# A change to a kernel

A Trainium2 kernel in raw Bass. Each change is traced through the code before it is run; then its result is given, and at the end why.

## The inputs

From the reference program:

~~~python
kernel_name = 'mk_vit_tower_postln_d2_tok_img256_r4_8ef08d'
~~~

The reference program's inputs, by name, type and shape:

~~~text
x: float32 [64, 1, 84, 84]
L0_tok_W: float32 [7, 64]
L0_tok_b: float32 [64]
L0_attn_Q: float32 [64, 64]
L0_attn_K: float32 [64, 64]
L0_attn_V: float32 [64, 64]
L0_ffn_Wr: float32 [64, 8]
L0_ffn_br: float32 [8]
L0_ffn_W1: float32 [8, 64, 64]
L0_ffn_b1: float32 [8, 64]
L0_ffn_g1: float32 [8, 64]
L0_ffn_be1: float32 [8, 64]
L0_ffn_m1: float32 [8, 64]
L0_ffn_v1: float32 [8, 64]
L0_ffn_W2: float32 [8, 64, 64]
L0_ffn_b2: float32 [8, 64]
L0_ffn_g2: float32 [8, 64]
L0_ffn_be2: float32 [8, 64]
L0_ffn_m2: float32 [8, 64]
L0_ffn_v2: float32 [8, 64]
L0_ffn_Wo: float32 [8, 64, 64]
L0_ffn_bo: float32 [8, 64]
L1_attn_E: float32 [64, 256]
L1_attn_Dx: float32 [256, 64]
L1_attn_Dy: float32 [256, 64]
L1_ffn_W_gat: float32 [64, 16]
L1_ffn_att_src: float32 [4, 4]
L1_ffn_att_dst: float32 [4, 4]
L1_ffn_b_gat: float32 [16]
L1_ffn_ln_gamma: float32 [16]
L1_ffn_ln_beta: float32 [16]
L1_ffn_W1: float32 [4, 64, 128]
L1_ffn_b1: float32 [4, 128]
L1_ffn_W2: float32 [4, 128, 64]
L1_ffn_b2: float32 [4, 64]
L1_ffn_edge_index: int32 [2, 262144]
~~~

## The kernel

This version passes the check below. Parts that the changes do not touch are left out, as marked.

~~~python
from contextlib import ExitStack
import numpy as np
import concourse.bass as bass
from concourse import mybir
ALU = mybir.AluOpType
ACT = mybir.ActivationFunctionType
F32 = mybir.dt.float32
BF16 = mybir.dt.bfloat16
I32 = mybir.dt.int32
AX_X = mybir.AxisListType.X
B, IMG = 64, 84
T, D = 64, 64
NTOK = B * T
P = 128
NC = NTOK // P
TILE = 512
NT = NTOK // TILE
CPT = TILE // P
EXP0, NPAIR = 8, 4
NSTATE, NH2 = 256, 2
EXP1, HID1 = 4, 128
HEADS = 4
# ... lines 23 to 26 left out
FAR = NTOK - 1
# ... lines 28 to 39 left out
PART = 256
ROW = 24
# ... lines 42 to 61 left out
def shape_constants():
# ... lines 63 to 72 left out
    pick = np.zeros((EXP0, NPAIR, P))
# ... lines 74 to 88 left out
    def __init__(self, eng, sem, base=0):
        self.eng, self.sem, self.base, self.n = eng, sem, base, 0
    def then(self, ins):
        self.mark(ins)
        self.wait()
# ... lines 94 to 99 left out
    def mark(self, ins):
        ins.then_inc(self.sem, 1)
        self.n += 1
        return self.n
# ... lines 104 to 107 left out
    st = ExitStack()
    st.sb = lambda name, shape, dt=F32: st.enter_context(nc.sbuf_tensor(name, shape, dt))
    st.sem = lambda name: new_semaphore(nc, G, name)
    return st
def new_semaphore(nc, G, name):
    G.semaphores.append(nc.alloc_semaphore(name=name))
# ... lines 114 to 118 left out
    G.semaphores = []
LG = 4
LC = NC // LG
class LayerNorm:
    def __init__(self, st, name, x, out, sq, xc=None):
# ... lines 124 to 144 left out
    def normalise(self, dve):
        own = self.steps
        for g in range(LG):
            c = slice(g * LC, (g + 1) * LC)
            dve.wait_ge(self.squared, g + 1)
            dve.tensor_reduce(self.var[:, c], self.sq[:, c, :], AX_X, ALU.add).then_inc(self.var_ready, 1)
# ... lines 151 to 157 left out
    def scalar(self, act, eps):
        for g in range(LG):
            c = slice(g * LC, (g + 1) * LC)
            act.wait_ge(self.centred, g + 1)
            act.activation(self.sq[:, c, :], self.x[:, c, :], ACT.Square).then_inc(self.squared, 1)
        act.wait_ge(self.var_ready, LG)
        act.activation(self.var[:, :], self.var[:, :], ACT.Sqrt, bias=eps, scale=1.0 / D).then_inc(self.std_ready, 1)
class ToFeatures:
    def __init__(self, st, name, src, dst, ready, ready_per_group):
        self.src, self.dst, self.ready, self.per = src, dst, ready, ready_per_group
        self.turned = st.sem(name + "_turned")
        self.kept_act = st.sem(name + "_kept_by_act")
        self.kept_dve = st.sem(name + "_kept_by_dve")
    def tensor(self, pe, G):
        for k in range(NT):
            if self.per:
                pe.wait_ge(self.ready, k * CPT // LC + 1)
# ... lines 175 to 177 left out
    def scalar(self, act, G):
        for k in range(0, NT, 2):
            act.wait_ge(self.turned, k + 1)
            act.copy(self.dst[:, k * TILE:(k + 1) * TILE], G.bank[k][0:D, :]).then_inc(self.kept_act, 1)
    def vector(self, dve, G):
        for k in range(1, NT, 2):
            dve.wait_ge(self.turned, k + 1)
            dve.tensor_copy(self.dst[:, k * TILE:(k + 1) * TILE], G.bank[k][0:D, :]).then_inc(self.kept_dve, 1)
    def wait(self, eng):
        eng.wait_ge(self.kept_act, NT // 2)
        eng.wait_ge(self.kept_dve, NT // 2)
def tokens_and_counts(nc, G, A):
    with stage(nc, G) as st:
        X = st.sb("images", [IMG, B, IMG])
# ... lines 192 to 221 left out
        e_in, c_in, own = st.sem("edges_in"), st.sem("hist_consts_in"), st.sem("counts_dve_steps")
# ... lines 223 to 230 left out
        with nc.Block() as block:
            @block.sync
            def _(sp):
                sp.dma_start(e_i[:, 0, :], ev[0]).then_inc(e_in, 16)
                sp.dma_start(e_i[:, 1, :], ev[1]).then_inc(e_in, 16)
                sp.dma_start(rows[:, :], A["c_rows"]).then_inc(par_in, 16)
                for i in range(0, 4, 2):
                    sp.dma_start(X[:, 16 * i:16 * i + 16, :], xv[:, 16 * i:16 * i + 16, :]).then_inc(img_in[i], 16)
                sp.dma_start(par[:, :], A["c_hi_parity"]).then_inc(c_in, 16)
                sp.dma_start(half[:, :], A["c_hi_half"]).then_inc(c_in, 16)
                sp.dma_start(G.ident[:, :], A["c_ident"]).then_inc(c_in, 16)
            @block.scalar
            def _(act):
# ... lines 244 to 246 left out
                for i in range(1, 4, 2):
                    act.dma_start(X[:, 16 * i:16 * i + 16, :], xv[:, 16 * i:16 * i + 16, :]).then_inc(img_in[i], 16)
                act.wait_ge(e_in, 32)
                act.copy(srcf[:, :], e_i[:, 0, :]).then_inc(float_s, 1)
                act.copy(dstf[:, :], e_i[:, 1, :]).then_inc(float_s, 1)
                act.wait_ge(lo_ready, 1)
                act.copy(lo[:, :], e_i[:, 1, :]).then_inc(float_s, 1)
                act.wait_ge(key_ready, 1)
                act.activation(G.keys[:, CAND:CAND + EW], srcf[:, :], ACT.Copy, bias=-1.0).then_inc(float_s, 1)
                for k in range(4):
                    act.wait_ge(wj_mm, k + 1)
                    act.copy(Wj[:, 8 * k:8 * k + 8, :], G.bank[4 + k][0:IMG, :]).then_inc(wj_kept, 1)
# ... lines 259 to 319 left out
            def _(dve):
                o = Steps(dve, own)
                dve.memset(zero[:, :], 0.0).then_inc(zero_s, 1)
                dve.wait_ge(e_in, 32)
# ... lines 324 to 335 left out
                dve.tensor_reduce(near_n[:, :], tmp[:, :], AX_X, ALU.add).then_inc(near_s, 1)
# ... lines 337 to 388 left out
def attention0_and_sort(nc, G, A):
    with stage(nc, G) as st:
# ... lines 391 to 394 left out
        Z = st.sb("z", [D, NTOK])
        HV = st.sb("h_and_v", [P, NC, 2 * D])
        other = st.sb("other_image", [P, P])
        S = st.sb("scores", [P, NC, P])
# ... lines 399 to 408 left out
        s_mm, s_max, s_neg, s_exp = st.sem("scores_mm"), st.sem("scores_max"), st.sem("scores_neg"), st.sem("probs")
# ... lines 410 to 420 left out
        ones = st.sb("ones_bf", [P, P], BF16)
# ... lines 422 to 446 left out
        rank_mm, read_s, sum_mm = st.sem("rank_mm"), st.sem("ranks_read"), st.sem("totals_mm")
        idx_s, scat, free = st.sem("slot_index_ready"), st.sem("slots_written"), st.sem("slot_buffers_free")
        cnt_s, cmax_s, seen = st.sem("bin_counted"), st.sem("bin_max_ready"), st.sem("slot_index_seen")
        left_s, lmax_s, seen_pe, seen_dve = (st.sem("left_ready"), st.sem("left_max_ready"), st.sem("ranks_read_seen"),
# ... lines 451 to 454 left out
        with nc.Block() as block:
            @block.gpsimd
            def _(pool):
# ... lines 458 to 464 left out
                with pool.Fori(0, n) as b:
                    pool.wait_ge(idx_s, b + 1)
                    pool.sem_inc(seen, 1)
# ... lines 468 to 487 left out
            def _(pe):
# ... lines 489 to 491 left out
                for k in range(NT):
                    pe.matmul(G.bank[k][0:D, :], GT[:, :], G.hT[:, k * TILE:(k + 1) * TILE],
                              start=True, stop=True).then_inc(z_mm, 1)
# ... lines 495 to 512 stand in the diff
                for k in range(4):
                    pe.wait_ge(t_act, 2 * k + 2)
# ... lines 515 to 526 left out
                with pe.Fori(0, n) as b:
# ... lines 528 to 538 left out
                    def total_rounds(js):
                        for t in range(16 * js[0], 16 * js[-1] + 16):
                            pe.matmul(total, ones[:, :], hot[:, t, :], start=False, stop=True, skip_group_check=True)
# ... lines 542 to 550 left out
                    add(zero[:, :], zero[:, :]).then_inc(sum_mm, 1)
                tf.tensor(pe, G)
            @block.scalar
            def _(act):
                act.wait_ge(g_mm, 1)
                act.copy(GT[:, :], G.bank[0][0:D, 0:D]).then_inc(g_kept, 1)
                for k in range(NT):
                    act.wait_ge(z_mm, k + 1)
                    act.copy(Z[:, k * TILE:(k + 1) * TILE], G.bank[k][0:D, :]).then_inc(z_act, 1)
                for k in range(NT):
                    act.wait_ge(hv_mm, k + 1)
                    act.copy(HV[:, k * CPT:(k + 1) * CPT, :], G.bank[k][:, :]).then_inc(hv_act, 1)
                for k in range(NT):
                    act.wait_ge(s_neg, k + 1)
                    for c in range(k * CPT, (k + 1) * CPT):
                        act.activation(S[:, c, :], S[:, c, :], ACT.Exp, bias=nmax[:, c:c + 1],
                                       accum_out=rsum[:, c:c + 1]).then_inc(s_exp, 1)
                for k in range(NT):
                    act.wait_ge(t_mm, k + 1)
                    act.copy(ET[:, k * CPT:(k + 1) * CPT, :], G.bank[k][:, :]).then_inc(t_act, 1)
                ln.scalar(act, G.ln_eps[:, 0:1])
                tf.scalar(act, G)
            @block.vector
            def _(dve):
                dve.memset(none[:, :], -1.0).then_inc(none_s, 1)
                dve.memset(ones[:, :], 1.0)
# ... lines 577 to 599 left out
                for k in range(NT):
                    dve.wait_ge(s_mm, k + 1)
                    for i in range(CPT):
# ... lines 603 to 606 left out
                        ins.then_inc(s_max, 1)
                    dve.wait_ge(s_max, (k + 1) * CPT)
# ... lines 609 to 612 left out
                with dve.Fori(0, n) as b:
                    o = Steps(dve, own, b * PER)
                    def rounds_of(work):
# ... lines 616 to 618 left out
                        dve.sem_inc(seen_dve, 1)
                        for js in ASKED:
                            at, j = o.n, js[0]
                            with dve.If(m - b * RB > j):
# ... lines 623 to 625 left out
                                dve.sem_inc(seen_dve, 1)
# ... lines 627 to 629 left out
                    def sort_round(keys):
                        def work(j):
                            for h in range(2):
                                top = sk[:, 16 * j + 8 * h:16 * j + 8 * h + 8]
                                o.then(dve.max(top, keys))
                                dve.sem_inc(seen_dve, 1)
                                o.then(dve.match_replace(keys, top, keys, -1.0))
                                dve.sem_inc(seen_dve, 1)
# ... lines 638 to 641 left out
                    dve.sem_inc(seen_dve, 1)
# ... lines 643 to 653 left out
                    dve.wait_ge(sum_mm, b)
                    o.mark(dve.tensor_copy(bin_f[:, :], full_i[:, :]))
                    o.then(dve.tensor_copy(bin_b[:, :], full_i[:, :]))
                    dve.sem_inc(seen_dve, 1)
# ... lines 658 to 664 left out
                    dve.sem_inc(seen_dve, 1)
                    for js in ASKED:
                        here = o.n
                        with dve.If(m - b * RB > js[0]):
                            for j in js:
                                one_hots(j)
                            dve.sem_inc(seen_dve, 1)
# ... lines 672 to 692 left out
                    dve.sem_inc(seen_dve, 1)
# ... lines 694 to 709 left out
                dve.wait_ge(sum_mm, n)
# ... lines 711 to 724 left out
                dve.wait_ge(s_exp, NC)
# ... lines 726 to 734 left out
def experts0(nc, G, A):
    with stage(nc, G) as st:
# ... lines 737 to 742 left out
        ones = st.sb("e0_ones", [1, P])
        pick = st.sb("e0_pick", [EXP0, NPAIR, P])
# ... lines 745 to 760 left out
        w_in, zero_s, bn_in = st.sem("e0_weights_in"), st.sem("e0_zeroed"), st.sem("e0_bn_in")
# ... lines 762 to 773 left out
        with nc.Block() as block:
# ... lines 775 to 779 left out
            def _(sp):
                sp.dma_start(W1[:, :, :].rearrange("d q (e h) -> d (q e) h", e=2),
                             A["L0_ffn_W1"].rearrange("e d h -> d e h")).then_inc(w_in, 16)
                sp.dma_start(Wo[:, :, :], A["L0_ffn_Wo"].rearrange("(q e) h d -> (e h) q d", e=2)).then_inc(w_in, 16)
                sp.dma_start(bo[:, :], A["L0_ffn_bo"]).then_inc(w_in, 16)
                sp.dma_start(Wr[:, :], A["L0_ffn_Wr"]).then_inc(w_in, 16)
                sp.dma_start(br[:, :], A["L0_ffn_br"].rearrange("(o e) -> o e", o=1)).then_inc(w_in, 16)
                sp.dma_start(pick[:, :, :], A["c_pick"]).then_inc(w_in, 16)
# ... lines 788 to 794 left out
            def _(pe):
                pe.wait_ge(w_in, 96)
# ... lines 797 to 799 left out
                pe.matmul(G.bank[7][:, 0:EXP0], ones[:, :], br[:, :], start=False, stop=True).then_inc(log_mm, 1)
                pe.wait_ge(gate_s, 1)
                pe.transpose(G.bank[6][0:EXP0, 0:P], gate[:, :], G.ident[:, :]).then_inc(gT_mm, 1)
# ... lines 803 to 841 left out
            def _(act):
# ... lines 843 to 867 left out
                ln.scalar(act, G.ln_eps[:, 0:1])
                tf.scalar(act, G)
            def residual(dve, k):
                dve.wait_ge(o_mm, k + 1)
                c = slice(k * CPT, (k + 1) * CPT)
                dve.tensor_tensor(R[:, c, :], G.bank[4 + k % 2][:, 0:CPT * D].rearrange("p (c d) -> p c d", d=D),
                                  G.tm[:, c, :], ALU.add).then_inc(o_s, 1)
            @block.vector
            def _(dve):
                o = Steps(dve, own)
                dve.memset(bn_eps[:, :], BN_EPS).then_inc(var_s, 1)
                dve.memset(ones[:, :], 1.0).then_inc(feat_s, 1)
                o.then(dve.tensor_reduce(feat[:, 0, :], G.hT[:, :].rearrange("d (b f) -> d f b", f=T), AX_X, ALU.add))
# ... lines 881 to 892 left out
                dve.tensor_reduce(gm[:, :], glog[:, :], AX_X, ALU.max, negate=True).then_inc(neg_s, 1)
# ... lines 894 to 900 left out
                for n in range(NT * NPAIR):
# ... lines 902 to 905 left out
                    dve.tensor_tensor(H2w[:, k % 2, q, :].rearrange("p (b f) -> p b f", f=T),
                                      H2[:, n % 2, :].rearrange("p (b f) -> p b f", f=T),
                                      wrep[:, q:q + 1, :].to_broadcast([P, TILE // T, T]), ALU.mult).then_inc(gw_s, 1)
                    if q == NPAIR - 1 and k >= 1:
                        residual(dve, k - 1)
                residual(dve, NT - 1)
                dve.wait_ge(o_s, NT)
                ln.vector(dve)
                tf.vector(dve, G)
def load_list(G, A, eng, k, list_in):
    eng.dma_start(G.raw[:, :], A["slots"].rearrange("(p s) o -> p (s o)", p=P)[:, bass.ds(k * PART, PART)]
                  ).then_inc(list_in, 16)
def sort_list(G, dve, o, rounds, seen=None):
    for j in rounds:
        top = G.sorted[:, 8 * j:8 * j + 8]
        o.then(dve.max(top, G.raw[:, :]))
        if seen is not None:
            dve.sem_inc(seen, 1)
        o.then(dve.match_replace(G.raw[:, :], top, G.raw[:, :], -1.0))
        if seen is not None:
            dve.sem_inc(seen, 1)
# ... lines 927 to 931 left out
def attention1(nc, G, A):
    with stage(nc, G) as st:
        DxT = st.sb("dx_t", [D, NSTATE])
# ... lines 935 to 944 stand in the diff
        small = st.sb("step_small", CH)
        gain = st.sb("step_gain", CH)
# ... lines 947 to 950 left out
        lnv = st.sb("lnv", [P, NC, D])
        xa = st.sb("xa", [P, NC, D])
# ... lines 953 to 962 stand in the diff
        lnv_n = LayerNorm(st, "lnv_n", G.tm, lnv, xb, xc=xa)
        lna = LayerNorm(st, "lna_n", xa, xb, lnv)
        lnw = LayerNorm(st, "lnw_n", xa, xb, lnv)
        lnh = LayerNorm(st, "lnh_n", xa, G.tm, lnv)
        ta = ToFeatures(st, "a_turn", xb, G.hT, lna.normed, True)
        th = ToFeatures(st, "ln3_turn", G.tm, G.hT, lnh.normed, True)
        with nc.Block() as block:
            @block.gpsimd
# ... lines 971 to 984 stand in the diff
                pe.wait_ge(ones_s, 1)
                def sums(k):
# ... lines 987 to 994 stand in the diff
                        n = 2 * k + g
                        if n >= 4:
                            pe.wait_ge(u_s, n - 3)
                        pe.matmul(G.bank[n % 4][:, :], DxT[:, g * P:(g + 1) * P], G.hT[:, k * TILE:(k + 1) * TILE],
                                  start=True, stop=True).then_inc(u_mm, 1)
# ... lines 1000 to 1007 stand in the diff
                        c = k * CPT + i
                        ins = pe.matmul(G.bank[2 * (k % 2) + i // 2][:, (i % 2) * 2 * P:(i % 2 + 1) * 2 * P],
                                        G.ident[0:NC, c:c + 1].to_broadcast([NC, P]),
                                        rates[:, :, :].rearrange("c r t -> c (r t)"), start=True, stop=True)
                    ins.then_inc(spread_mm, 1)
                spread(0)
                spread(1)
                for k in range(NT):
# ... lines 1016 to 1018 left out
                    for i in range(CPT):
                        c = slice((k * CPT + i) * P, (k * CPT + i + 1) * P)
                        for g in range(NH2):
                            ins = pe.matmul(G.bank[4 + k % 4][:, i * P:(i + 1) * P], X[:, g, c], X[:, g, c],
                                            start=(g == 0), stop=(g == NH2 - 1))
                    ins.then_inc(st_mm, 1)
                    if k + 2 < NT:
                        spread(k + 2)
                for k in range(4):
                    pe.wait_ge(sm_s, 2 * k + 2)
                    pe.wait_ge(lnv_n.normed, k + 1)
# ... lines 1030 to 1034 left out
                for k in range(NT):
                    pe.wait_ge(ta.kept_dve if k % 2 else ta.kept_act, k // 2 + 1)
                    for g in range(NH2):
# ... lines 1038 to 1042 left out
                        pe.matmul(G.bank[n % 8][:, :], DyT[:, g * P:(g + 1) * P], G.hT[:, k * TILE:(k + 1) * TILE],
                                  start=True, stop=True).then_inc(y_mm, 1)
                for k in range(4):
                    if k == 0:
                        pe.wait_ge(y_s, 16)
                    for i in range(8):
                        c = 8 * k + i
                        for g in range(NH2):
                            ins = pe.matmul(G.bank[k][:, i * D:(i + 1) * D], X[:, g, c * P:(c + 1) * P], Ew[:, g, :],
# ... lines 1052 to 1066 stand in the diff
                lnh.scalar(act, G.ln_eps[:, 0:1])
                th.scalar(act, G)
# ... lines 1069 to 1077 stand in the diff
                o.wait()
# ... lines 1079 to 1085 stand in the diff
                o.mark(dve.tensor_copy(by_image(gain, 1, 5), by_image(small, 0, 4)))
                o.mark(dve.scalar_tensor_tensor(out=by_image(gain, 5, T), in0=by_image(peak, 0, T - 5), scalar=0.0,
                                                in1=by_image(small, 4, T - 1), op0=ALU.is_equal, op1=ALU.mult))
# ... lines 1089 to 1101 left out
                dve.sem_inc(rate_s, 1)
                def mask(k):
                    dve.wait_ge(st_mm, k + 1)
                    dve.tensor_tensor(SM[:, k * CPT:(k + 1) * CPT, :],
                                      G.bank[4 + k % 4][:, :].rearrange("p (c t) -> p c t", t=P),
                                      decay[:, :].unsqueeze(1).to_broadcast([P, CPT, P]), ALU.mult).then_inc(sm_s, 1)
                for k in range(NT):
                    dve.wait_ge(spread_mm, k + 1)
                    for h in range(2):
                        bank = G.bank[2 * (k % 2) + h]
                        r3 = bank[:, :].rearrange("p (c r t) -> p c r t", c=2, r=2)
                        x3 = [X[:, g, k * TILE + h * 2 * P:k * TILE + (h + 1) * 2 * P].rearrange("p (c t) -> p c t", t=P)
                              for g in range(NH2)]
                        for g in range(NH2):
                            o.mark(dve.tensor_tensor(x3[g], x3[g], r3[:, :, 0, :], ALU.mult))
                        o.wait()
                        for g in range(NH2):
# ... lines 1119 to 1125 left out
                mask(NT - 1)
# ... lines 1127 to 1135 left out
                for n in range(2 * NT):
                    x = X[:, n % 2, (n // 2) * TILE:(n // 2 + 1) * TILE]
# ... lines 1138 to 1144 left out
                dve.wait_ge(v_s, 4)
                lnw.vector(dve)
                dve.wait_ge(lnw.normed, LG)
# ... lines 1148 to 1153 stand in the diff
        slot = st.sb("fill_slot", [P, 8])
        full = st.sb("fill_full", [P, 8])
        f_i = st.sb("fill_full_i", [P, 8], I32)
# ... lines 1157 to 1162 left out
        done, seen = st.sem("fill_done"), st.sem("fill_index_seen")
        per = PART // 8
        with nc.Block() as block:
            @block.gpsimd
            def _(pool):
# ... lines 1168 to 1170 left out
                with pool.If(n > 1):
                    with pool.Fori(0, (n - 1) * per) as i:
                        pool.wait_ge(idx_s, i + 1)
                        pool.sem_inc(seen, 1)
# ... lines 1175 to 1203 left out
def graph_and_experts(nc, G, A):
    with stage(nc, G) as st:
        sb, sem = st.sb, st.sem
        W1 = sb("e1_w1", [D, EXP1, HID1])
        b1 = sb("e1_b1", [HID1, EXP1])
# ... lines 1209 to 1219 stand in the diff
        row_i = sb("list_row_i", [P, NC], I32)
        rowf = sb("list_row", [P, NC])
        loc = sb("list_node", [P, PART])
# ... lines 1223 to 1225 left out
        mb = sb("after_penalty", [P, PART])
        endf = sb("segment_end", [P, NC])
# ... lines 1228 to 1234 stand in the diff
        MB = sb("edge_max_back", [P, HEADS, PART])
        Wt = sb("edge_weight", [P, HEADS, PART])
        MSG = sb("edge_msg", [P, 16, PART])
        ge = MSG[:, :, :].rearrange("p f n -> p (f n)").bitcast(BF16).rearrange("p (c n) -> p c n", c=NC)
        R = sb("segment_rows", [P, PART, ROW])
        HH = R[:, :, :].rearrange("p n f -> p (n f)")[:, 0:2 * EXP1 * TILE].rearrange("p (u e t) -> p u e t", u=2,
                                                                                      e=EXP1)
        N = sb("node_rows", [P, NC, ROW])
        m_run = sb("node_max", [P, NC, HEADS])
        m_new = sb("node_max_new", [P, NC, HEADS])
        den = sb("node_den", [P, NC, HEADS])
        agg = sb("node_agg", [P, NC, 16])
        lr = [sb(f"node_lrelu{i}", [P, NC, HEADS]) for i in range(3)]
        zz = sb("node_z", [P, 3, NC, HEADS])
        t16 = sb("node_t16", [P, NC, 16])
        gp = {n: sb("gat_" + n, [P, 16]) for n in ("bias", "gamma", "beta")}
        before = sb("expert_before", [P, 16])
        s1, s2, s3 = sb("gate_s1", [P, NC]), sb("gate_s2", [P, NC]), sb("gate_s3", [P, NC])
        sc, ex, rk = sb("gate_scores", [P, NC, EXP1]), sb("gate_exp", [P, NC, EXP1]), sb("gate_rank", [P, NC, EXP1])
        p1, p2 = sb("gate_pairs", [P, NC, EXP1, EXP1]), sb("gate_pairs2", [P, NC, EXP1, EXP1])
# ... lines 1255 to 1261 stand in the diff
        sq_a, sq_b, std_a, std_b, ex_a, ex_b = (sem("gate_centred"), sem("gate_squared"), sem("gate_var"),
                                                sem("gate_std"), sem("gate_logits"), sem("gate_exps"))
        PER, RPP = 512, PART // 8 * 2 + 8
        fold = PART // 16
        def per_node(x, n):
            return x.unsqueeze(3).to_broadcast([P, NC, HEADS, n])
        def passes(eng):
            return eng.value_load(G.passes[0:1, 0:1], min_val=1, max_val=NEDGE // PART)
# ... lines 1270 to 1288 stand in the diff
                n = passes(sp)
                with sp.Fori(0, n) as k:
                    with sp.If(k > 0):
                        sp.wait_ge(list_free, k)
                        load_list(G, A, sp, k, list_in)
                    sp.wait_ge(rows_s, k + 1)
                    sp.dma_start(A["ends"].rearrange("(p s) f -> p s f", p=P), R[:, :, :]).then_inc(rows_out, 16)
            @block.gpsimd
# ... lines 1297 to 1304 stand in the diff
                    pool.wait_ge(list_ready, k + 1)
                    pool.sem_inc(seen, 1)
                    for g in range(fold):
                        with pool.If(m + k * fold > g):
                            for j in range(16 * g, 16 * g + 16):
                                pool.indirect_dma_start(Gt[:, j, :], None, A["table"],
                                                        bass.IndirectOffsetOnAxis(ap=G.src_i[:, j:j + 1], axis=0)
                                                        ).then_inc(gat, 16)
                    pool.wait_ge(rows_out, 16 * k + 16)
                    pool.sem_inc(seen, 1)
                    for c in range(NC):
                        pool.indirect_dma_start(N[:, c, :], None, A["ends"],
                                                bass.IndirectOffsetOnAxis(ap=end_i[:, c:c + 1], axis=0)
# ... lines 1318 to 1330 stand in the diff
                    for h in range(2):
                        n = 2 * k + h
                        if n >= 2:
                            pe.wait_ge(x_s, n - 1)
                        pe.matmul(G.bank[6 + h][:, :], ones[:, :], b2[:, :, :].rearrange("o i f -> o (i f)"),
                                  start=True, stop=True)
                        for i in range(2):
                            for e in range(EXP1):
                                ins = pe.matmul(G.bank[6 + h][:, (i * EXP1 + e) * D:(i * EXP1 + e + 1) * D],
# ... lines 1340 to 1342 left out
                for k in range(NT):
                    for e in range(EXP1):
                        n = k * EXP1 + e
                        if n >= EXP1:
                            pe.wait_ge(gelu_s, n - EXP1 + 1)
                        pe.matmul(G.bank[2 + n % 4][:, :], W1[:, e, :], G.hT[:, k * TILE:(k + 1) * TILE], start=True,
# ... lines 1349 to 1351 left out
                layer2(NT - 1)
            def keep_experts(act, k):
                for n in (2 * k, 2 * k + 1):
                    act.wait_ge(l2_mm, n + 1)
                    act.copy(G.xo[:, 2 * n:2 * n + 2, :], G.bank[6 + n % 2][:, :]).then_inc(x_s, 1)
            @block.scalar
            def _(act):
                act.wait_ge(e_in, 80)
                for n in range(NT * EXP1):
                    k, e = n // EXP1, n % EXP1
# ... lines 1362 to 1366 left out
                    if k and e == EXP1 - 1:
                        keep_experts(act, k - 1)
                keep_experts(act, NT - 1)
# ... lines 1370 to 1380 left out
                act.activation(s3[:, :], s2[:, :], ACT.Sqrt, bias=G.ln_eps[:, 0:1], scale=1.0 / 16).then_inc(std_b, 1)
                act.wait_ge(ex_a, 1)
                act.activation(ex[:, :, :], sc[:, :, :], ACT.Exp).then_inc(ex_b, 1)
# ... lines 1384 to 1403 stand in the diff
                o.mark(dve.memset(cont[:, 0:1], 0.0))
                o.mark(dve.memset(contb[:, PART - 1:PART], 0.0))
                o.mark(dve.memset(N[:, :, 16:20], 1.0))
                o.mark(dve.tensor_copy(N[:, :, 0:16], G.tab[:, :, 0:16]))
                o.mark(dve.tensor_copy(N[:, :, 20:24], G.tab[:, :, 16:20]))
                o.mark(dve.tensor_copy(den[:, :, :], G.n_far[:, :].unsqueeze(2).to_broadcast([P, NC, HEADS])))
                dve.wait_ge(far_in, 16)
                o.mark(dve.tensor_tensor(agg[:, :, :], G.n_far[:, :].unsqueeze(2).to_broadcast([P, NC, 16]),
                                         G.far[:, 0:16].unsqueeze(1).to_broadcast([P, NC, 16]), ALU.mult))
                o.then(dve.tensor_scalar(s1[:, :], G.n_far[:, :], 0.0, -BIG, ALU.is_equal, ALU.mult))
                o.then(dve.tensor_tensor(m_run[:, :, :], s1[:, :].unsqueeze(2).to_broadcast([P, NC, HEADS]),
                                         G.far[:, 16:20].unsqueeze(1).to_broadcast([P, NC, HEADS]), ALU.add))
                def merge(f, step):
                    f.then(dve.tensor_tensor(m_new[:, :, :], m_run[:, :, :], N[:, :, 20:24], ALU.max))
                    for i, m in enumerate((m_run[:, :, :], N[:, :, 20:24], m_new[:, :, :])):
                        f.mark(dve.tensor_tensor(lr[i][:, :, :], m, G.tab[:, :, 20:24], ALU.add))
# ... lines 1420 to 1443 left out
                with dve.Fori(0, n) as k:
                    f = Steps(dve, own, k * PER)
                    with dve.If(k > 0):
                        r = Steps(dve, sort_s, k * RPP)
                        dve.wait_ge(list_in, 16 * k)
                        dve.sem_inc(seen_dve, 1)
                        sort_list(G, dve, r, range(PART // 8), seen_dve)
# ... lines 1451 to 1458 left out
                    f.then(dve.tensor_tensor(ge[:, :, :], G.sorted[:, :].unsqueeze(1).to_broadcast([P, NC, PART]),
                                             thr[:, :].unsqueeze(2).to_broadcast([P, NC, PART]), ALU.is_ge))
                    f.then(dve.tensor_reduce(endf[:, :], ge[:, :, :], AX_X, ALU.add))
# ... lines 1462 to 1468 left out
                    for c in range(NC):
                        own_score = (Wt, MB)[c % 2]
                        for h in range(HEADS):
                            f.mark(dve.tensor_scalar(own_score[:, h, :], loc[:, :], float(c),
                                                     G.tab[:, c, 20 + h:21 + h], ALU.is_equal, ALU.mult))
# ... lines 1474 to 1476 left out
                    dve.wait_ge(gat, m * 256 + k * (16 * PART))
# ... lines 1478 to 1484 left out
                    dve.wait_ge(x_s, 2 * NT)
# ... lines 1486 to 1543 left out
                other = sc[:, :, :].unsqueeze(2).to_broadcast([P, NC, EXP1, EXP1])
                mine = sc[:, :, :].unsqueeze(3).to_broadcast([P, NC, EXP1, EXP1])
                o.mark(dve.tensor_tensor(p1[:, :, :, :], other, mine, ALU.is_gt))
                o.mark(dve.tensor_tensor(p2[:, :, :, :], other, mine, ALU.is_equal))
                o.then(dve.tensor_reduce(s1[:, :], sc[:, :, :], AX_X, ALU.max))
                o.mark(dve.tensor_tensor(p2[:, :, :, :].rearrange("p c e f -> p c (e f)"),
                                         p2[:, :, :, :].rearrange("p c e f -> p c (e f)"),
                                         before[:, :].unsqueeze(1).to_broadcast(b16), ALU.mult))
                o.then(dve.tensor_tensor(sc[:, :, :], sc[:, :, :], s1[:, :].unsqueeze(2).to_broadcast([P, NC, EXP1]),
# ... lines 1553 to 1555 left out
                o.then(dve.tensor_reduce(rk[:, :, :], p1[:, :, :, :], AX_X, ALU.add))
# ... lines 1557 to 1559 left out
                o.then(dve.tensor_reduce(s2[:, :], ex[:, :, :], AX_X, ALU.add))
                o.then(dve.reciprocal(s2[:, :], s2[:, :]))
                o.then(dve.tensor_tensor(G.gates[:, :, :], ex[:, :, :],
                                         s2[:, :].unsqueeze(2).to_broadcast([P, NC, EXP1]), ALU.mult))
def combine(nc, G, A):
    with stage(nc, G) as st:
# ... lines 1566 to 1569 left out
        with nc.Block() as block:
            @block.vector
            def _(dve):
                o = Steps(dve, own)
                for e in range(EXP1):
                    g = G.gates[:, :, e:e + 1].to_broadcast([P, NC, D])
# ... lines 1576 to 1579 left out
            def _(act):
                ln.scalar(act, G.ln_eps[:, 0:1])
# ... lines 1582 to 1588 left out
def program(nc, A):
    A["slots"] = nc.dram_tensor("bin_slots", [NSLOT, 1], F32).ap()
    A["table"] = nc.dram_tensor("node_table", [NTOK, ROW], F32).ap()
    A["ends"] = nc.dram_tensor("segment_table", [P * PART, ROW], F32).ap()
    G = Shared()
    with stage(nc, G) as st:
        G.bank = [st.enter_context(nc.psum_tensor(f"bank{i}", [P, TILE], F32)) for i in range(8)]
        G.hT = st.sb("h_features", [D, NTOK])
        G.ident = st.sb("ident", [P, P])
        G.ln_eps = st.sb("ln_eps", [P, 1])
        G.rounds = st.sb("sort_rounds", [P, 1], I32)
        G.batches = st.sb("sort_batches", [P, 1], I32)
        G.slot_key = st.sb("slot_key", [P, SORTED])
        G.slot_idx = st.sb("slot_index", [P, SORTED], I32)
        G.passes = st.sb("graph_passes", [P, 1], I32)
        G.groups = st.sb("first_groups", [P, 1], I32)
        G.n_bin = st.sb("n_bin", [P, 1])
        G.n_far = st.sb("n_far", [P, NC])
        G.keys = st.sb("edge_keys_then_tokens", [P, CAND + EW])
        G.tm = G.keys[:, 0:NC * D].rearrange("p (c d) -> p c d", d=D)
        tokens_and_counts(nc, G, A)
        G.raw = st.sb("list_raw", [P, PART])
        G.sorted = st.sb("list_sorted", [P, PART])
        G.valid = st.sb("list_valid", [P, PART])
        G.key_i = st.sb("list_key_i", [P, PART], I32)
        G.place_i = st.sb("list_place_i", [P, PART], I32)
        G.src_i = st.sb("list_src_i", [P, PART], I32)
# ... lines 1616 to 1624 stand in the diff
        graph_and_experts(nc, G, A)
        combine(nc, G, A)
_INS = ["x", "L0_tok_W", "L0_tok_b", "L0_attn_Q", "L0_attn_K", "L0_attn_VT", "L0_ffn_Wr", "L0_ffn_br", "L0_ffn_W1",
        "L0_ffn_W2", "L0_ffn_Wo", "L0_ffn_bo", "L1_attn_DxT", "L1_attn_DyT", "L1_attn_ET", "L1_ffn_W_gat",
        "L1_ffn_att_src", "L1_ffn_att_dst", "L1_ffn_b_gat", "L1_ffn_ln_gamma", "L1_ffn_ln_beta", "L1_ffn_W1",
# ... lines 1630 to 1638 left out
def kernel(**inputs):
# ... lines 1640 to 1644 left out
    arrays, A = {}, {}
    def declare(name, a):
        arrays[f"in_{name}"] = np.ascontiguousarray(a)
        return nc.dram_tensor(f"in_{name}", a.shape, mybir.dt.from_np(a.dtype), kind="ExternalInput").ap()
    for name in _INS:
        A[name] = declare(name, data[name])
# ... lines 1651 to 1653 left out
        A[name] = declare(name, consts[name])
# ... lines 1655 to 1658 left out
~~~

## The check

Each version is built for the chip and then run in the instruction-level simulator with its race detector on. The run must end, and the outputs must be finite and agree with the reference within bounds. A version can fail by a data race, a semaphore race, a deadlock, NaN or inf, wrong values, a read of memory that it has not written, or a refusal by the build. The simulator fills memory that was never written with NaN and refuses most reads of bytes that still belong to an earlier tile. The race detector takes semaphore waits and drains, with what follows from them, as order. Queue order serves between TensorE's matmuls and transposes, except in the row-tile case below; on another engine it does not order a compute instruction's write after an earlier compute instruction's read, whatever the distance. It also counts as data races, when nothing orders them, two engines on one PSUM bank and 32-partition quadrant, reads included; two matmuls from different row tiles of one tiling mode into one bank and quadrant; and two Pool instructions in which different Q7 cores both read or both write the same 16 partitions, the cores being counted from each operand's start partition. A wait on an engine's compute instruction covers its earlier compute instructions. Most reads of SBUF or PSUM bytes last written under another tensor's name are refused, padding included.

## Change 1, to the kernel above

~~~diff
--- before.py
+++ after.py
@@ -495,18 +495,19 @@
                 for k in range(NT):
                     pe.wait_ge(z_act, k + 1)
                     for i in range(CPT):
+                        c = slice((k * CPT + i) * P, (k * CPT + i + 1) * P)
+                        ins = pe.matmul(G.bank[k][:, i * P:(i + 1) * P], Z[:, c], G.hT[:, c], start=True, stop=True)
+                    ins.then_inc(s_mm, 1)
+                for k in range(NT):
+                    pe.wait_ge(s_max, (k + 1) * CPT)
+                    for i in range(CPT):
                         c = k * CPT + i
                         ins = pe.matmul(G.bank[k][:, i * P:(i + 1) * P], G.hT[:, c * P:(c + 1) * P], IV[:, :],
                                         start=True, stop=True)
                     ins.then_inc(hv_mm, 1)
                 for k in range(NT):
+                    pe.wait_ge(s_exp, (k + 1) * CPT)
                     pe.wait_ge(hv_act, k + 1)
-                    for i in range(CPT):
-                        c = slice((k * CPT + i) * P, (k * CPT + i + 1) * P)
-                        ins = pe.matmul(G.bank[k][:, i * P:(i + 1) * P], Z[:, c], G.hT[:, c], start=True, stop=True)
-                    ins.then_inc(s_mm, 1)
-                for k in range(NT):
-                    pe.wait_ge(s_exp, (k + 1) * CPT)
                     for i in range(CPT):
                         ins = pe.transpose(G.bank[k][:, i * P:(i + 1) * P], S[:, k * CPT + i, :], G.ident[:, :])
                     ins.then_inc(t_mm, 1)
@@ -935,10 +936,9 @@
         DyT = st.sb("dy_t", [D, NSTATE])
         Ew = st.sb("e_w", [P, NH2, D])
         decay = st.sb("decay", [P, P])
-        ones = st.sb("ones_col", [P, 1])
+        pick = st.sb("pick_chunk", [P, 2 * NC - 1])
         X = st.sb("state_x", [P, NH2, NTOK])
         CH = [NC, P]
-        tok_sum = st.sb("token_sums", [P, NC])
         u = st.sb("step_sums", CH)
         first = st.sb("step_is_first", CH)
         peak = st.sb("step_peak", CH)
@@ -953,10 +953,16 @@
         xb = st.sb("xb", [P, NC, D])
         par_in = st.sem("attn1_params_in")
         ones_s = st.sem("attn1_ones")
-        u_mm, u_s, sum_mm, sum_s = st.sem("u_mm"), st.sem("u_relu"), st.sem("sum_mm"), st.sem("sum_kept")
+        u_mm, u_s, sum_mm = st.sem("u_mm"), st.sem("u_relu"), st.sem("sum_mm")
         own, x_s = st.sem("attn1_dve_steps"), st.sem("state_x_ready")
+        Wg = st.sb("gat_w", [D, ROW])
+        att = st.sb("gat_att", [D, 2, HEADS * EXP1])
+        wa = st.sb("gat_w_att", [D, 2, HEADS * EXP1])
+        w_in, wg_s, tab_mm, tab_s, tab_out = (st.sem("gat_weights_in"), st.sem("gat_w_ready"), st.sem("table_mm"),
+                                              st.sem("table_kept"), st.sem("table_out"))
+        gt_s = st.sem("gathered_zeroed")
         scat, all_out = st.sem("slots_written_2"), st.sem("all_slots_written")
-        list_in, turn_mm, rate_s, spread_mm = (st.sem("first_list_in"), st.sem("sums_turned"), st.sem("rates_ready"),
+        list_in, rate_s, spread_mm = (st.sem("first_list_in"), st.sem("rates_ready"),
                                                st.sem("rates_spread"))
         st_mm, sm_s, a_mm, a_s = st.sem("st_mm"), st.sem("sm_masked"), st.sem("a_mm"), st.sem("a_kept")
         y_mm, y_s, v_mm, v_s = st.sem("y_mm"), st.sem("y_s"), st.sem("v_mm"), st.sem("v_kept")
@@ -971,14 +977,23 @@
             def _(pool):
                 scatter_last_batch(G, A, pool, scat, range(MIDDLE, RB))
                 pool.sem_inc(all_out, 1)
+                pool.memset(G.gathered[:, :, :], 0.0).then_inc(gt_s, 1)
+                pool.wait_ge(gt_s, 1)
             @block.sync
             def _(sp):
                 sp.dma_start(DxT[:, :], A["L1_attn_DxT"]).then_inc(par_in, 16)
                 sp.dma_start(DyT[:, :], A["L1_attn_DyT"]).then_inc(par_in, 16)
                 sp.dma_start(Ew[:, :, :], A["L1_attn_ET"].rearrange("(g p) d -> p g d", g=NH2)).then_inc(par_in, 16)
                 sp.dma_start(decay[:, :], A["c_decay"]).then_inc(par_in, 16)
+                sp.dma_start(Wg[:, 0:16], A["L1_ffn_W_gat"]).then_inc(w_in, 16)
+                for i, n in enumerate((A["L1_ffn_att_src"], A["L1_ffn_att_dst"])):
+                    sp.dma_start(att[:, i, :], n.rearrange("(o h) e -> o (h e)", o=1).to_broadcast([D, 16])
+                                 ).then_inc(w_in, 16)
                 sp.wait_ge(all_out, 1)
                 load_list(G, A, sp, 0, list_in)
+                sp.wait_ge(tab_s, 2)
+                sp.dma_start(A["table"].rearrange("(c p) f -> p c f", p=P), G.tab[:, :, :]).then_inc(tab_out, 16)
+                sp.wait_ge(tab_out, 16)
             @block.tensor
             def _(pe):
                 pe.wait_ge(par_in, 64)
@@ -987,8 +1002,9 @@
                     pe.wait_ge(u_s, 2 * k + 2)
                     for c in range(k * CPT, (k + 1) * CPT):
                         for g in range(NH2):
-                            ins = pe.matmul(G.bank[4][:, c:c + 1], X[:, g, c * P:(c + 1) * P], ones[:, :],
-                                            start=(g == 0), stop=(g == NH2 - 1))
+                            ins = pe.matmul(G.bank[5][0:NC, 0:P], pick[:, NC - 1 - c:2 * NC - 1 - c],
+                                            X[:, g, c * P:(c + 1) * P], start=(c == 0 and g == 0),
+                                            stop=(c == NC - 1 and g == NH2 - 1))
                     return ins
                 for k in range(NT):
                     for g in range(NH2):
@@ -1000,8 +1016,6 @@
                     if k:
                         sums(k - 1)
                 sums(NT - 1).then_inc(sum_mm, 1)
-                pe.wait_ge(sum_s, 1)
-                pe.transpose(G.bank[5][0:NC, 0:P], tok_sum[:, :], G.ident[:, :]).then_inc(turn_mm, 1)
                 pe.wait_ge(rate_s, 1)
                 def spread(k):
                     for i in range(CPT):
@@ -1052,15 +1066,23 @@
                                             start=(g == 0), stop=(g == NH2 - 1))
                     ins.then_inc(v_mm, 1)
                 th.tensor(pe, G)
+                pe.wait_ge(wg_s, 1)
+                for h in range(2):
+                    pe.wait_ge(th.kept_act, 2 * h + 2)
+                    pe.wait_ge(th.kept_dve, 2 * h + 2)
+                    for i in range(16):
+                        c = 16 * h + i
+                        ins = pe.matmul(G.bank[h][:, i * ROW:(i + 1) * ROW], G.hT[:, c * P:(c + 1) * P], Wg[:, :],
+                                        start=True, stop=True)
+                    ins.then_inc(tab_mm, 1)
             @block.scalar
             def _(act):
                 for n in range(2 * NT):
+                    if n == 4:
+                        lnv_n.scalar(act, G.ln_eps[:, 0:1])
                     act.wait_ge(u_mm, n + 1)
                     act.activation(X[:, n % 2, (n // 2) * TILE:(n // 2 + 1) * TILE], G.bank[n % 4][:, :],
                                    ACT.Relu).then_inc(u_s, 1)
-                lnv_n.scalar(act, G.ln_eps[:, 0:1])
-                act.wait_ge(sum_mm, 1)
-                act.copy(tok_sum[:, :], G.bank[4][:, 0:NC]).then_inc(sum_s, 1)
                 lna.scalar(act, G.ln_eps[:, 0:1])
                 ta.scalar(act, G)
                 lnw.scalar(act, G.ln_eps[:, 0:1])
@@ -1069,9 +1091,15 @@
             @block.vector
             def _(dve):
                 o = Steps(dve, own)
-                dve.memset(ones[:, :], 1.0).then_inc(ones_s, 1)
+                o.then(dve.memset(pick[:, :], 0.0))
+                dve.memset(pick[:, NC - 1:NC], 1.0).then_inc(ones_s, 1)
                 lnv_n.centre(dve)
                 lnv_n.normalise(dve)
+                dve.wait_ge(w_in, 48)
+                o.then(dve.tensor_tensor(wa[:, :, :], att[:, :, :], Wg[:, 0:16].unsqueeze(1).to_broadcast([D, 2, 16]),
+                                         ALU.mult))
+                dve.tensor_reduce(Wg[:, 16:24], wa[:, :, :].rearrange("d s (h e) -> d (s h) e", e=EXP1), AX_X,
+                                  ALU.add).then_inc(wg_s, 1)
                 dve.wait_ge(list_in, 16)
                 sort_list(G, dve, o, range(0, EARLY_SORT))
                 o.mark(dve.memset(first[:, :], 1.0))
@@ -1079,7 +1107,7 @@
                 o.then(dve.memset(first[:, ::T], 0.0))
                 def by_image(x, a, b):
                     return x[:, :].rearrange("c (b t) -> c b t", t=T)[:, :, a:b]
-                dve.wait_ge(turn_mm, 1)
+                dve.wait_ge(sum_mm, 1)
                 o.then(dve.tensor_copy(u[:, :], G.bank[5][0:NC, 0:P]))
                 o.then(dve.tensor_tensor_scan(peak[:, :], first[:, :], u[:, :], 0.0, ALU.mult, ALU.max))
                 o.then(dve.tensor_scalar(small[:, :], peak[:, :], L1_EPS, DECAY / L1_EPS - 1.0, ALU.is_lt, ALU.mult))
@@ -1148,6 +1176,10 @@
                 o.then(dve.tensor_tensor(xa[:, :, :], xb[:, :, :], G.tm[:, :, :], ALU.add))
                 lnh.vector(dve)
                 th.vector(dve, G)
+                for h in range(2):
+                    dve.wait_ge(tab_mm, h + 1)
+                    dve.tensor_copy(G.tab[:, 16 * h:16 * h + 16, :], G.bank[h][:, 0:16 * ROW].rearrange(
+                        "p (c f) -> p c f", f=ROW)).then_inc(tab_s, 1)
 def graph_fill(nc, G, A):
     with stage(nc, G) as st:
         base = st.sb("fill_base", [P, 8])
@@ -1209,11 +1241,7 @@
         W2 = sb("e1_w2", [HID1, EXP1, D])
         b2 = sb("e1_b2", [1, 2, EXP1 * D])
         ones = sb("e1_ones", [1, P])
-        Wg = sb("gat_w", [D, ROW])
-        att = sb("gat_att", [D, 2, HEADS * EXP1])
-        wa = sb("gat_w_att", [D, 2, HEADS * EXP1])
-        w_in, e_in, wg_s = sem("gat_weights_in"), sem("e1_weights_in"), sem("gat_w_ready")
-        tab_mm, tab_s, tab_out, far_in = sem("table_mm"), sem("table_kept"), sem("table_out"), sem("far_row_in")
+        e_in, far_in = sem("e1_weights_in"), sem("far_row_in")
         l1_mm, gelu_s, l2_mm, x_s = sem("e1_l1_mm"), sem("e1_gelu"), sem("e1_l2_mm"), sem("e1_out_kept")
         thr_i = sb("node_thresholds_i", [P, NC], I32)
         thr = sb("node_thresholds", [P, NC])
@@ -1228,7 +1256,7 @@
         have = sb("node_has_edges", [P, NC])
         no = sb("no_edges_penalty", [P, NC])
         end_i = sb("segment_end_i", [P, NC], I32)
-        Gt = sb("gathered", [P, PART, ROW])
+        Gt = G.gathered
         AS = sb("edge_src", [P, HEADS, PART])
         AD = sb("edge_dst", [P, HEADS, PART])
         MF = sb("edge_max", [P, HEADS, PART])
@@ -1255,7 +1283,7 @@
         list_ready = sem("list_ready")
         par_in, iota_s, own0, own = sem("gat_params_in"), sem("list_iotas"), sem("graph_dve_setup"), sem("graph_dve_steps")
         list_free, list_in, sort_s = sem("list_free"), sem("list_in"), sem("list_sorting")
-        gat, gt_s, seen, seen_dve = sem("rows_gathered"), sem("gathered_zeroed"), sem("pool_seen"), sem("dve_seen")
+        gat, seen, seen_dve = sem("rows_gathered"), sem("pool_seen"), sem("dve_seen")
         dif_s, w_s, rows_s, rows_out, ends_in = (sem("exponents_ready"), sem("weights_ready"), sem("segment_rows_ready"),
                                                  sem("segment_rows_out"), sem("node_rows_in"))
         nd_s, ne_s = sem("rescale_exponents"), sem("rescales_ready")
@@ -1270,19 +1298,12 @@
         with nc.Block() as block:
             @block.sync
             def _(sp):
-                sp.dma_start(Wg[:, 0:16], A["L1_ffn_W_gat"]).then_inc(w_in, 16)
-                for i, n in enumerate((A["L1_ffn_att_src"], A["L1_ffn_att_dst"])):
-                    sp.dma_start(att[:, i, :], n.rearrange("(o h) e -> o (h e)", o=1).to_broadcast([D, 16])
-                                 ).then_inc(w_in, 16)
+                sp.dma_start(G.far[:, :], A["table"][FAR:FAR + 1, :].to_broadcast([P, ROW])).then_inc(far_in, 16)
                 sp.dma_start(W1[:, :, :], A["L1_ffn_W1"].rearrange("e d h -> d e h")).then_inc(e_in, 16)
                 sp.dma_start(b1[:, :], A["L1_ffn_b1T"]).then_inc(e_in, 16)
                 sp.dma_start(W2[:, :, :], A["L1_ffn_W2"].rearrange("e h d -> h e d")).then_inc(e_in, 16)
                 for i in range(2):
                     sp.dma_start(b2[:, i, :], A["L1_ffn_b2"].rearrange("(o e) d -> o (e d)", o=1)).then_inc(e_in, 16)
-                sp.wait_ge(tab_s, 2)
-                sp.dma_start(A["table"].rearrange("(c p) f -> p c f", p=P), G.tab[:, :, :]).then_inc(tab_out, 16)
-                sp.wait_ge(tab_out, 16)
-                sp.dma_start(G.far[:, :], A["table"][FAR:FAR + 1, :].to_broadcast([P, ROW])).then_inc(far_in, 16)
                 for n, a in (("bias", A["L1_ffn_b_gat"]), ("gamma", A["L1_ffn_ln_gamma"]), ("beta", A["L1_ffn_ln_beta"])):
                     sp.dma_start(gp[n][:, :], a.rearrange("(o f) -> o f", o=1).to_broadcast([P, 16])).then_inc(par_in, 16)
                 sp.dma_start(before[:, :], A["c_before"]).then_inc(par_in, 16)
@@ -1297,8 +1318,6 @@
             def _(pool):
                 pool.iota(thr_i[:, :], [[2 * NTOK, NC]], base=0, channel_multiplier=0).then_inc(iota_s, 1)
                 pool.iota(row_i[:, :], [[0, NC]], base=0, channel_multiplier=PART).then_inc(iota_s, 1)
-                pool.wait_ge(gt_s, 1)
-                pool.wait_ge(tab_out, 16)
                 n = passes(pool)
                 m = pool.value_load(G.groups[0:1, 0:1], min_val=1, max_val=fold)
                 with pool.Fori(0, n) as k:
@@ -1318,13 +1337,6 @@
                                                 ).then_inc(ends_in, 16)
             @block.tensor
             def _(pe):
-                pe.wait_ge(wg_s, 1)
-                for h in range(2):
-                    for i in range(16):
-                        c = 16 * h + i
-                        ins = pe.matmul(G.bank[h][:, i * ROW:(i + 1) * ROW], G.hT[:, c * P:(c + 1) * P], Wg[:, :],
-                                        start=True, stop=True)
-                    ins.then_inc(tab_mm, 1)
                 pe.wait_ge(e_in, 80)
                 def layer2(k):
                     pe.wait_ge(gelu_s, EXP1 * (k + 1))
@@ -1384,20 +1396,9 @@
             @block.vector
             def _(dve):
                 o = Steps(dve, own0)
-                dve.memset(Gt[:, :, :], 0.0).then_inc(gt_s, 1)
                 dve.sem_inc(list_ready, 1)
                 dve.sem_inc(sort_s, RPP)
                 o.mark(dve.memset(ones[:, :], 1.0))
-                dve.wait_ge(w_in, 48)
-                o.then(dve.tensor_tensor(wa[:, :, :], att[:, :, :], Wg[:, 0:16].unsqueeze(1).to_broadcast([D, 2, 16]),
-                                         ALU.mult))
-                dve.tensor_reduce(Wg[:, 16:24], wa[:, :, :].rearrange("d s (h e) -> d (s h) e", e=EXP1), AX_X,
-                                  ALU.add).then_inc(wg_s, 1)
-                for h in range(2):
-                    dve.wait_ge(tab_mm, h + 1)
-                    dve.tensor_copy(G.tab[:, 16 * h:16 * h + 16, :], G.bank[h][:, 0:16 * ROW].rearrange(
-                        "p (c f) -> p c f", f=ROW)).then_inc(tab_s, 1)
-                dve.wait_ge(tab_s, 2)
                 dve.wait_ge(iota_s, 2)
                 o.mark(dve.tensor_copy(thr[:, :], thr_i[:, :]))
                 o.mark(dve.tensor_copy(rowf[:, :], row_i[:, :]))
@@ -1616,9 +1617,10 @@
         attention0_and_sort(nc, G, A)
         experts0(nc, G, A)
         fresh_semaphores(nc, G)
+        G.gathered = st.sb("gathered", [P, PART, ROW])
+        G.tab = st.sb("node_rows_own", [P, NC, ROW])
         attention1(nc, G, A)
         graph_fill(nc, G, A)
-        G.tab = st.sb("node_rows_own", [P, NC, ROW])
         G.far = st.sb("far_row", [P, ROW])
         G.gates = st.sb("gates", [P, NC, EXP1])
         G.xo = st.sb("expert_out", [P, NC, EXP1 * D])
~~~

### Trace

1. Hunks in order.
 - attention0, PE: scores move ahead of the h/v matmuls; same banks 0-7, semaphores `s_mm`, `s_max`, `hv_mm`, `s_exp`, `hv_act`.
 - attention1, tensors: `pick` [128, 63] replaces `ones`; `tok_sum` goes. `Wg`, `att`, `wa` and `w_in`, `wg_s`, `tab_mm`, `tab_s`, `tab_out`, `gt_s` arrive; `sum_s` and `turn_mm` go.
 - attention1, Pool: memset of `G.gathered`. SP: weight loads and the table store.
 - attention1, PE: sums go to bank 5 rows 0:32; the transpose goes; table matmuls go to banks 0 and 1.
 - attention1, ACT: `lnv_n.scalar` moves to n == 4. DVE: `pick`, `wa`, `Wg[:, 16:24]`, wait on `sum_mm`, copies into `G.tab`.
 - graph_and_experts: those allocations, loads, waits, matmuls and copies leave; `Gt = G.gathered`; the `G.far` load comes first on SP.
 - program: `G.gathered` and `G.tab` are allocated before attention1.

2. attention0. Does `pe.wait_ge(s_max, (k + 1) * CPT)` free bank k? At k = 0 it asks 4, at k = 3 16, at k = 7 32. The DVE gives one `s_max` per chunk by `ins.then_inc(s_max, 1)`. ACT's Exp reads `S` in SBUF, so the scores leave PSUM on the DVE. Lines 603 to 606, which do it, are left out; a later DVE read of the bank, in 609 to 612, cannot be excluded from the print, but nothing printed shows one.

3. Is there a cycle there? ACT runs Z copies, HV copies, then Exp. HV copy 0 waits `hv_mm` 1, which needs `s_max` 4, which needs `s_mm` 1, which needs `z_act` 1. No link returns to ACT's later Exp. Transposes wait `s_exp` and `hv_act`, so bank k is drained of HV first. The printed chain is acyclic.

4. Sums. For c = 0 the slice is `pick[:, 31:63]`, its one at column 0; c = 16 gives 15:47, one at column 16; c = 31 gives 0:32, one at column 31. Output row c gets chunk c's token sums and zeros from the rest. `start` holds only at c = 0, g = 0 and `stop` at c = 31, g = 1. The Trainium skill's PSUM page says `first_mm` clears one bank over the written quadrants, so the `start=True` matmuls into banks 0-3 in between leave bank 5 alone. The first state product in bank 5 comes after `pe.wait_ge(rate_s, 1)`, past the DVE copy into `u`. Shapes agree: [32, 128].

5. Who writes `pick` before PE reads it? `o.then(dve.memset(pick[:, :], 0.0))` waits, then the one column increments `ones_s`, and PE waits `ones_s` 1. Covered.

6. ACT at n == 4. `lnv_n.scalar` waits on `centred` and `var_ready`. The DVE reaches `centre` and `normalise` right after the `pick` memsets, with no wait on PE. PE meanwhile may stall on `u_s`, but nothing in the layer norm needs PE. No deadlock.

7. Table weights. `w_in` gets 16 + 2 × 16 = 48, and the DVE waits 48. These loads stand ahead of `sp.wait_ge(all_out, 1)`, so they do not hang on the Pool scatter. `wa` is complete through `o.then` before the reduce into `Wg[:, 16:24]`; PE waits `wg_s`.

8. Table matmuls. h = 0 reads hT chunks 0-15, tiles 0-3: ACT keeps tiles 0 and 2, DVE 1 and 3, and both waits are for 2. h = 1 asks 4 and 4, all eight tiles. Bank 0 was read by ACT's tile 0 and bank 1 by DVE's tile 1; both are finished by those counts. Sixteen outputs of 24 columns are 384, inside one bank. The copy into `G.tab` follows `tab_mm`; the store follows `tab_s` 2; SP then waits `tab_out` 16.

9. `G.gathered`: Pool writes every byte, 256 × 24 × 4 = 24576 per partition, in SBUF, fp32, and waits `gt_s`. Its first reader and the gathers sit two blocks later, behind the ends of two blocks. It is now live in attention1 too; that stage's full space total cannot be formed from the print, while the graph stage loses small tensors.

10. Now the removed blocks in graph_and_experts and the waits that went with them. Pool's `gt_s` and `tab_out` waits guarded work now finished and waited for in attention1. The `G.far` load reads a table whose store SP waited for. PE's `pe.wait_ge(wg_s, 1)` had a second effect: on the DVE, `o.mark(dve.memset(ones[:, :], 1.0))` stood before the reduce that incremented `wg_s`, so the wait covered that memset as well. What orders `ones` now?

11. The reader is `pe.matmul(G.bank[6 + h][:, :], ones[:, :], b2[:, :, :]...` in `layer2`. PE's waits ahead of it: `e_in` 80, five SP loads (W1, b1, W2, two b2) with no DVE wait in front; `gelu_s` 4 at `layer2(0)`; at n ≥ 2, `x_s`. The hunk ends where `for h in range(2):` starts, so no printed gap lies between.

12. Could `gelu_s` or `x_s` carry DVE order? ACT starts with `act.wait_ge(e_in, 80)`; `keep_experts` waits `l2_mm`, a PE count, and increments `x_s` itself. Lines 1362 to 1366 and 1349 to 1351 are left out; the printed code around them gives the DVE nothing to signal for there, since the expert weights come from SP and `G.hT` from an earlier block.

13. Could the memset's own increment reach PE? It marks `own0`, which is a DVE step semaphore; no printed PE line waits on it. The memset lies inside this block, so the block's start does not order it either. `ones` is newly allocated as `e1_ones`, so the write is the only source of these bytes.

14. What shows? In time, the small memset runs near the block's start, while PE needs the weight loads and four gelus first, so the values would probably be right. The pair DVE write / PE read of `ones` still has no order: an unordered access in SBUF, on every schedule.

15. Weighing. The accumulation in bank 5, the table move and the score reorder hold on the printed lines, with the unseen score lines a small risk. The certain fault is the lost cover of `wg_s` over `e1_ones`; the forecast is that the race detector reports the DVE memset against the PE matmul.

Verdict before the run: it fails with a data race (chance of passing: 7 in 100).

### Result

The version failed with a data race.

~~~text
RaceCondition: Single-core race (core 0)
READ(e1_ones) without proper synchronization with prior op WRITE(e1_ones) which is DVE instruction #2006, but this READ is only synchronized with DVE instructions through #2005.
Prior Instruction I-9999 : DVE Memset out=[dt.float32@e1_ones_set:[[128, 1], [1, 128]]] mode=Const constant=1065353216  update:S[graph_dve_setup]++1
Current Instruction I-9645 :  PE Matmult wait:S[e1_gelu]>=4 out=[dt.float32@bank6_set:[[512, 128], [1, 512]]] in=[dt.float32@e1_b2_set:[[512, 1], [1, 512]], dt.float32@e1_ones_set:[[128, 1], [1, 128]]] start_tensor_calc=True stop_tensor_calc=True tile_size=(32, 128) tile_position=(0, 0) 
~~~

## Trying a fix

Steps 10 to 14 found this fault: the message's WRITE, DVE #2006, is the `e1_ones` memset and its READ the `layer2` bias matmul into bank 6, waiting only for `e1_gelu` 4. The memset's increment of `graph_dve_setup`, `own0`, is the first; PE must wait for it.

~~~diff
--- before.py
+++ after.py
@@ -1338,4 +1338,5 @@
             @block.tensor
             def _(pe):
+                pe.wait_ge(own0, 1)
                 pe.wait_ge(e_in, 80)
                 def layer2(k):
~~~

The memset is the first instruction marked on `own0`, so a count of 1 puts it before every PE matmul of this block. Later DVE increments of `own0` follow the counted one, so they should raise no semaphore race. The memset waits for nothing from PE, so no cycle arises, and no space is added. What remains is a later fault, in the graph passes or in the values, that this race hid; the trace shows none. Chance of passing: 87 in 100.

The patched version passed the check.

The pass confirms that `pe.wait_ge(own0, 1)` orders the memset before the read; the patched version was not run on a chip. The cause's "waiting only for `e1_gelu` 4" is the matmul's own wait: PE had also passed `e_in` at 80. The patch cures the fault and keeps the whole change. It also holds first-layer matmuls, which do not read `ones`, behind the memset; the wait could stand in `layer2`.

## Why change 1 failed

The check's rule decides the case: a wait on an engine's compute instruction covers its earlier compute instructions, and covers none after it. In the passing kernel the memset stood on the DVE before the `tensor_reduce` that incremented `wg_s`, so PE's wait for that reduce carried the memset too.

On a chip, the architecture page says engines run in parallel and synchronise only through semaphores, so stale `ones` is possible. The memset likely finishes well before PE gets there; not run.

The trace in hindsight. The forecast was right, and by the real cause. Step 10 decided it by asking what else the removed `wg_s` wait covered, and steps 11 to 13 followed the reader and the memset to their semaphores. Step 12 rested on left-out ACT and PE lines; the message settles that they carry no DVE order as far as the memset. Step 2 rested on left-out score reads and step 9 on a space total that could not be formed. The patched version keeps the reorder and the early `G.gathered` and passes, so neither doubt is a fault under the check. Step 14's guess that the values would probably be right was not tested.

To carry over. When a change removes or moves a wait, list every instruction that the wait also covered, and for each one that a later access still depends on, find order, such as another wait, that reaches that access.
